# A change to a kernel

A Trainium2 kernel in raw Bass. Each change is traced through the code before it is run; then its result is given, and at the end why.

## The inputs

From the reference program:

~~~python
kernel_name = 'mk_rec_standalone_d1_rec_r8_7b5d07'
_drawn_inputs = setup_inputs
def setup_inputs(seed: int=0):
    np.random.seed(seed)
    _w = jnp.asarray
    def _rec_inputs():
        import jax
        import jax.numpy as jnp
        _rk = jax.random.key(seed)
        r_padded_embeddings = -0.000161372 + 0.999968 * jax.random.normal(jax.random.fold_in(_rk, 1), (512, 200, 128), jnp.float32)
        r_lengths = jax.random.randint(jax.random.fold_in(_rk, 2), (512,), 1, 200, jnp.int32)
        return (r_padded_embeddings, r_lengths)
    r_padded_embeddings, r_lengths = _rec_inputs()
    def _L0_rec_setup():
        import jax, jax.numpy as jnp
        import numpy as np
        LN_EPS = 1e-05
        key = jax.random.key(seed)
        k1, k2, k3 = jax.random.split(key, 3)
        B, L, D = (512, 200, 128)
        padded_embeddings = jax.random.normal(k1, (B, L, D), dtype=jnp.float32)
        lengths = jnp.maximum(jax.random.randint(k2, (B,), 0, L), 1).astype(jnp.int64)
        w_att = jax.random.normal(k3, (D,), dtype=jnp.float32) * (1.0 / np.sqrt(D))
        b_att = jnp.zeros((1,), dtype=jnp.float32)
        ln_gamma = jnp.ones((D,), dtype=jnp.float32)
        ln_beta = jnp.zeros((D,), dtype=jnp.float32)
        return {'padded_embeddings': padded_embeddings, 'lengths': lengths, 'w_att': w_att, 'b_att': b_att, 'ln_gamma': ln_gamma, 'ln_beta': ln_beta}
    _L0_rec_all = _L0_rec_setup()
    _L0_rec_in = {k: v for k, v in _L0_rec_all.items() if k in ('w_att', 'b_att', 'ln_gamma', 'ln_beta')}
    del _L0_rec_all
    return {'r_padded_embeddings': r_padded_embeddings, 'r_lengths': r_lengths, 'L0_rec_w_att': _L0_rec_in['w_att'], 'L0_rec_b_att': _L0_rec_in['b_att'], 'L0_rec_ln_gamma': _L0_rec_in['ln_gamma'], 'L0_rec_ln_beta': _L0_rec_in['ln_beta']}
def setup_inputs(seed=0):
    import zlib
    import numpy as np
    out = dict(_drawn_inputs(seed))
    spreads = {'L0_rec_ln_gamma': (1.0, 0.2), 'L0_rec_ln_beta': (0.0, 0.1)}
    factors = {}
    for name, (base, spread) in spreads.items():
        noise = np.random.default_rng([zlib.crc32(name.encode()), seed]).standard_normal(out[name].shape)
        drawn = base * np.exp(spread * noise) if base else spread * noise
        out[name] = jnp.asarray(drawn.astype(out[name].dtype))
    for name, factor in factors.items():
        out[name] = (out[name] * factor).astype(out[name].dtype)
    return out
~~~

## The kernel

This version passes the check below. Lines that stand in the diff are not repeated here, as marked.

~~~python
from contextlib import ExitStack
import concourse.bass as bass
from concourse import mybir
ALU = mybir.AluOpType
ACT = mybir.ActivationFunctionType
AX_X = mybir.AxisListType.X
F32 = mybir.dt.float32
I32 = mybir.dt.int32
P = 128
LN_EPS = 1e-5
MASKED = -3.0e38
def attention_pool_layernorm(nc, x, lengths, w_att, b_att, ln_gamma, ln_beta, out):
    B, L, D = x.shape
    SEGS = 8
    ROWS = L // SEGS
    TB = P // SEGS
    TILES = B // TB
    PB = 2 * TB
    GROUPS = P // PB
    SLOTS = 2 * GROUPS
    ROUNDS = TILES // SLOTS
    BUFS = 4
    QUAD = 32
    LAST, LAST_ROUND = TILES - 1, ROUNDS - 1
    LAST_PAIR = TILES // 2 - 1
# ... lines 26 to 44 stand in the diff
    len_tiles = lengths.rearrange("(t b) -> t b", b=TB)
    with ExitStack() as ctx:
        def sb(name, shape, dt=F32):
            return ctx.enter_context(nc.sbuf_tensor(name, shape, dt))
        def psum(name, shape):
            return ctx.enter_context(nc.psum_tensor(name, shape, F32))
# ... lines 51 to 60 stand in the diff
        len_i = sb("len_i", [TILES, TB], I32)
        len_f = sb("len_f", [TILES, TB])
        len_off = sb("len_off", [TILES, TB])
        len_end = sb("len_end", [TILES, TB])
        len_exp = sb("len_exp", [TILES, TB, SEGS])
        len_p = sb("len_p", [P, TILES])
# ... lines 67 to 75 stand in the diff
        neg_batch_max = sb("neg_batch_max", [P, 2, QUAD // SEGS])
        neg_max = sb("neg_max", [P, 2, QUAD])
        probs = sb("probs", [P, BUFS, ROWS])
        seg_sum = sb("seg_sum", [P, BUFS])
        weights = sb("weights", [P, BUFS, ROWS, PB])
        partial = sb("partial", [P, 2, D])
        raw = sb("raw", [P, ROUNDS, D])
        stats = sb("stats", [P, 6])
        mean_var = sb("mean_var", [P, 2])
        var = sb("var", [P, ROUNDS])
        eps_z2 = sb("eps_z2", [P, ROUNDS])
        std = sb("std", [P, ROUNDS])
# ... lines 88 to 103 stand in the diff
        setup_step = sem("setup_step")
# ... lines 105 to 112 stand in the diff
        masked_ready = sem("masked_ready")
        seg_max_ready = sem("seg_max_ready")
        turned_ready = sem("turned_ready")
        batch_max_ready = sem("batch_max_ready")
        neg_max_ready = sem("neg_max_ready")
        probs_ready = sem("probs_ready")
        weights_ready = sem("weights_ready")
        end_weights_ready = sem("end_weights_ready")
        tiles_summed = sem("tiles_summed")
        partial_copied = sem("partial_copied")
        raw_summed = sem("raw_summed")
        z_summed = sem("z_summed")
        raw_copied = sem("raw_copied")
        stats_ready = sem("stats_ready")
        mean_var_ready = sem("mean_var_ready")
        eps_z2_ready = sem("eps_z2_ready")
        std_ready = sem("std_ready")
        rstd_ready = sem("rstd_ready")
        var_ready = sem("var_ready")
        scaled_ready = sem("scaled_ready")
        result_ready = sem("result_ready")
# ... lines 134 to 155 stand in the diff
            sp.dma_start(out_rounds[:, LAST_ROUND, :], result[:, LAST_ROUND, :]).then_inc(out_written, 16)
            sp.wait_ge(out_written, 2 * 16)
        @block.gpsimd
        def _(pool):
            pool.memset(ident[:, :], 1.0).then_inc(select_step, 1)
            pool.memset(sel[:, :], 1.0).then_inc(select_step, 1)
            pool.wait_ge(select_step, 2)
            pool.affine_select(out=ident[:, :], in_=ident[:, :], compare_op=ALU.is_equal, fill=0.0, base=0,
                               pattern=[[-1, P]], channel_multiplier=1).then_inc(consts_made, 1)
            pool.affine_select(out=sel[:, :], in_=sel[:, :], compare_op=ALU.is_ge, fill=0.0, base=SEGS * TB,
                               pattern=[[-SEGS, 3 * TB]], channel_multiplier=1).then_inc(select_step, 1)
            pool.wait_ge(select_step, 3)
            pool.affine_select(out=sel[:, :], in_=sel[:, :], compare_op=ALU.is_ge, fill=0.0,
                               base=SEGS - 1 - SEGS * TB,
                               pattern=[[SEGS, 3 * TB]], channel_multiplier=-1).then_inc(consts_made, 1)
            pool.iota(pos[:, :], pattern=[[1, ROWS]], base=0, channel_multiplier=ROWS,
                      allow_small_or_imprecise_dtypes=True).then_inc(consts_made, 1)
            pool.iota(len_off[:, :], pattern=[[L, TB]], base=0, channel_multiplier=0,
                      allow_small_or_imprecise_dtypes=True).then_inc(consts_made, 1)
            pool.memset(seg_max[:, :, :], 0.0).then_inc(zeros_written, 1)
            for b in range(BUFS):
                other = (1 - b % 2) * TB
# ... lines 178 to 257 stand in the diff
                    act.wait_ge(mean_var_ready, ROUNDS)
                    variance = mean_var[:, 1:2]
                else:
                    act.wait_ge(var_ready, g + 1)
                    variance = var[:, g:g + 1]
                act.activation(std[:, g:g + 1], variance, ACT.Sqrt,
                               bias=eps_z2[:, g:g + 1]).then_inc(std_ready, 1)
# ... lines 265 to 317 stand in the diff
                dve.wait_ge(len_landed, 16)
                dve.tensor_copy(len_f[:, :], len_i[:, :]).then_inc(setup_step, 1)
                dve.wait_ge(setup_step, 2)
                dve.tensor_tensor(len_end[:, :], len_f[:, :], len_off[:, :], ALU.add).then_inc(setup_step, 1)
                dve.wait_ge(setup_step, 3)
                dve.tensor_copy(len_exp[:, :, :],
                                len_end[:, :].unsqueeze(2).to_broadcast([TILES, TB, SEGS])).then_inc(len_exp_ready, 1)
            def make_penalty():
                dve.wait_ge(len_p_ready, 1)
# ... lines 327 to 374 stand in the diff
                              ).then_inc(neg_max_ready, 1)
            CHAIN = (mask, segment_max, turn, across_segments, turn_back)
            def read_raw(g):
                dve.wait_ge(raw_summed, GROUPS * (g + 1))
                dve.bn_stats(stats[:, :], raw_ps[:, 0:D]).then_inc(stats_ready, 1)
# ... lines 380 to 388 stand in the diff
                dve.reciprocal(rstd[:, lo:hi], std[:, lo:hi]).then_inc(rstd_ready, 1)
# ... lines 390 to 432 stand in the diff
            dve.tensor_tensor(
                weights[:, b, DVE_SPREAD:ROWS, half * TB:(half + 1) * TB],
# ... lines 435 to 441 stand in the diff
            g = LAST_ROUND
# ... lines 443 to 449 stand in the diff
def kernel(**inputs):
    import numpy as _np
    import concourse.bacc as _bacc
    from concourse import mybir as _mybir
    from concourse.bass_utils import run_bass_kernel_spmd as _run
    nc = _bacc.Bacc("TRN2", target_bir_lowering=False, num_devices=1)
    arrays, args = {}, []
    for name in _INS:
        a = _np.ascontiguousarray(inputs[name])
        arrays[f"in_{name}_dram"] = a
        args.append(nc.dram_tensor(f"in_{name}_dram", a.shape, _mybir.dt.from_np(a.dtype), kind="ExternalInput").ap())
    B, _, D = inputs['r_padded_embeddings'].shape
    args.append(nc.dram_tensor("out_dram", (B, D), _mybir.dt.float32, kind="ExternalOutput").ap())
    attention_pool_layernorm(nc, *args)
    r = _run(nc, [arrays], core_ids=[0])
    return r.results[0]["out_dram"]
~~~

## The check

Each version is built for the chip and then run in the instruction-level simulator with its race detector on. The run must end, and the outputs must be finite and agree with the reference within bounds. A version can fail by a data race, a semaphore race, a deadlock, NaN or inf, wrong values, a read of memory that it has not written, or a refusal by the build. The simulator fills memory that was never written with NaN and refuses most reads of bytes that still belong to an earlier tile.

## Change 1, to the kernel above

~~~diff
--- before.py
+++ after.py
@@ -26,19 +26,33 @@
     FIRST_LOADS = ((0, 8), (8, 17), (17, ROWS))
     LOADS = ((0, ROWS),)
     LAST_LOADS = ((0, 8), (8, 17), (17, 22), (22, ROWS))
-    POOL_PARTS = (((3, 8), (8, 12)), ((3, 8), (8, 12)))
-    LAST_PARTS = ((3, 8), (8, 12))
+    POOL_PARTS = ((3, 8), (8, 12))
     POOL_FIRST, POOL_ROWS = 3, 9
     DVE_SPREAD = 9
-    def loads_of(t):
-        return FIRST_LOADS if t == 0 else LAST_LOADS if t == LAST else LOADS
-    def pool_parts(t):
-        return LAST_PARTS if t == LAST else POOL_PARTS[t % 2]
-    def load_with(t, j):
-        return [k for k, (lo, hi) in enumerate(loads_of(t)) if lo <= j < hi][0]
-    def dve_rows(t):
-        (lo, _), (_, hi) = pool_parts(t)[0], pool_parts(t)[-1]
-        return [j for j in range(ROWS) if not lo <= j < hi]
+    HEAD = 6
+    def tile(g, i):
+        return SLOTS * g + i
+    def pair_of(g, i):
+        return GROUPS * g + i // 2
+    def since(g, i, n):
+        return not isinstance(g, int) or tile(g, i) >= n
+    def is_first(g, i):
+        return isinstance(g, int) and tile(g, i) == 0
+    def is_last(g, i):
+        return isinstance(g, int) and tile(g, i) == LAST
+    def loads_of(g, i):
+        return FIRST_LOADS if is_first(g, i) else LAST_LOADS if is_last(g, i) else LOADS
+    def load_with(g, i, j):
+        return [k for k, (lo, hi) in enumerate(loads_of(g, i)) if lo <= j < hi][0]
+    DVE_ROWS = [j for j in range(ROWS) if not POOL_PARTS[0][0] <= j < POOL_PARTS[-1][1]]
+    def each_tile(eng, step):
+        for t in range(HEAD):
+            step(0, t)
+        with eng.Fori(0, LAST_ROUND) as g:
+            for i in range(HEAD, HEAD + SLOTS):
+                step(g, i)
+        for i in range(HEAD, SLOTS):
+            step(LAST_ROUND, i)
     assert L % SEGS == 0 and D == P and PB == 32 and TILES % SLOTS == 0 and SLOTS % BUFS == 0
     x_tiles = x.rearrange("(t b) (s j) d -> t (b s) (j d)", b=TB, s=SEGS)
     out_rounds = out.rearrange("(g p) d -> p g d", p=P)
@@ -51,10 +65,11 @@
         def sem(name):
             return ctx.enter_context(nc.semaphore(name))
         xs = [sb(f"x_slot{s}", [P, ROWS, D]) for s in range(SLOTS)]
+        ones = sb("ones", [1, P])
+        rows_in = sb("rows_in", [1, 3 * D + 1])
         w_rep = sb("w_rep", [P, D])
-        gamma_rep = sb("gamma_rep", [P, D])
-        beta_rep = sb("beta_rep", [P, D])
-        b_rep = sb("b_rep", [P, 1])
+        rest_rep = sb("rest_rep", [P, 2 * D + 1])
+        gamma_rep, beta_rep, b_rep = rest_rep[:, 0:D], rest_rep[:, D:2 * D], rest_rep[:, 2 * D:2 * D + 1]
         ident = sb("ident", [P, P])
         sel = sb("sel", [P, 3 * TB])
         fold = sb("fold", [P, PB])
@@ -67,9 +82,8 @@
         pos = sb("pos", [P, ROWS])
         is_pad = sb("is_pad", [P, TILES, ROWS])
         penalty = sb("penalty", [P, TILES, ROWS])
-        dve_prods = sb("dve_prods", [P, 2, ROWS, D])
+        dve_prods = sb("dve_prods", [P, 2, ROWS - POOL_ROWS, D])
         pool_prods = sb("pool_prods", [P, 2, POOL_ROWS, D])
-        scores = sb("scores", [P, BUFS, ROWS])
         masked = sb("masked", [P, BUFS, ROWS])
         seg_max = sb("seg_max", [P, 2, QUAD])
         turned = sb("turned", [P, 2, QUAD])
@@ -88,16 +102,18 @@
         rstd = sb("rstd", [P, ROUNDS])
         scaled = sb("scaled", [P, ROUNDS, D])
         result = sb("result", [P, ROUNDS, D])
-        w_ps = psum("w_ps", [P, 512])
-        len_ps = psum("len_ps", [P, 512])
+        vec_ps = psum("vec_ps", [P, 512])
+        w_ps, gamma_ps = vec_ps[:, 0:D], vec_ps[:, D:2 * D]
+        scores_bank = psum("scores_bank", [P, 512])
+        scores = scores_bank[:, 0:BUFS * ROWS].rearrange("p (b j) -> p b j", b=BUFS)
         partial_ps = [psum(f"partial_ps{k}", [P, 512]) for k in range(2)]
         raw_ps = psum("raw_ps", [P, 512])
         z_ps = psum("z_ps", [P, 512])
+        len_ps = psum("len_ps", [P, 512])
         w_landed = sem("w_landed")
         len_landed = sem("len_landed")
-        b_landed = sem("b_landed")
-        gamma_landed = sem("gamma_landed")
-        beta_landed = sem("beta_landed")
+        rest_landed = sem("rest_landed")
+        ones_made = sem("ones_made")
         select_step = sem("select_step")
         consts_made = sem("consts_made")
         zeros_written = sem("zeros_written")
@@ -105,8 +121,12 @@
         len_exp_ready = sem("len_exp_ready")
         len_p_ready = sem("len_p_ready")
         w_ps_ready = sem("w_ps_ready")
-        x_landed = [[sem(f"x_landed{s}_{k}") for k in range(max(len(loads_of(t)) for t in range(s, TILES, SLOTS)))]
-                    for s in range(SLOTS)]
+        w_rep_ready = sem("w_rep_ready")
+        rest_ps_ready = sem("rest_ps_ready")
+        rest_rep_ready = sem("rest_rep_ready")
+        x_landed = [sem(f"x_landed{s}") for s in range(SLOTS)]
+        x_first_landed = [sem(f"x_first_landed{k}") for k in range(1, len(FIRST_LOADS))]
+        x_end_landed = [sem(f"x_end_landed{k}") for k in range(1, len(LAST_LOADS))]
         dve_scores = sem("dve_scores")
         prods_ready = sem("prods_ready")
         act_scores = sem("act_scores")
@@ -134,22 +154,31 @@
         out_written = sem("out_written")
         def row_vector(v):
             return v.rearrange("(o d) -> o d", o=1)
-        def landed(t, k):
-            return x_landed[t % SLOTS][k]
-        def landings(t, k):
-            return 16 * sum(k < len(loads_of(u)) for u in range(t % SLOTS, t + 1, SLOTS))
-        def chain_of(t):
-            return t // 2 if t < LAST - 1 else LAST_PAIR + t - (LAST - 1)
+        def wait_landed(eng, g, i, k):
+            if k == 0:
+                eng.wait_ge(x_landed[i % SLOTS], 16 * (g + i // SLOTS + 1))
+            else:
+                eng.wait_ge((x_first_landed if is_first(g, i) else x_end_landed)[k - 1], 16)
+        def of_round(buf, g):
+            return buf[:, bass.ds(g, 1), :].rearrange("p o d -> p (o d)")
         block = ctx.enter_context(nc.Block())
         @block.sync
         def _(sp):
-            for t in range(TILES):
-                s = t % SLOTS
-                if t >= SLOTS:
-                    sp.wait_ge(tiles_summed, t - SLOTS + 1)
-                for k, (lo, hi) in enumerate(loads_of(t)):
+            def load(g, i):
+                s = i % SLOTS
+                for k, (lo, hi) in enumerate(loads_of(g, i)):
+                    landed = x_landed[s] if k == 0 else (x_first_landed if is_first(g, i) else x_end_landed)[k - 1]
                     sp.dma_start(xs[s][:, lo:hi, :].rearrange("p j d -> p (j d)"),
-                                 x_tiles[t, :, lo * D:hi * D]).then_inc(landed(t, k), 16)
+                                 x_tiles[tile(g, i), :, lo * D:hi * D]).then_inc(landed, 16)
+            for i in range(SLOTS):
+                load(0, i)
+            with sp.Fori(1, LAST_ROUND) as g:
+                for i in range(SLOTS):
+                    sp.wait_ge(tiles_summed, tile(g, i) - SLOTS + 1)
+                    load(g, i)
+            for i in range(SLOTS):
+                sp.wait_ge(tiles_summed, tile(LAST_ROUND, i) - SLOTS + 1)
+                load(LAST_ROUND, i)
             sp.wait_ge(result_ready, LAST_ROUND)
             sp.dma_start(out_rounds[:, 0:LAST_ROUND, :], result[:, 0:LAST_ROUND, :]).then_inc(out_written, 16)
             sp.wait_ge(result_ready, ROUNDS)
@@ -178,80 +207,87 @@
                 pool.memset(weights[:, b, :, other:other + TB], 0.0).then_inc(zeros_written, 1)
             pool.wait_ge(consts_made, 4)
             pool.wait_ge(zeros_written, 1 + BUFS)
-            pool.wait_ge(w_landed, 16)
-            def multiply(t):
-                if t >= 2:
-                    pool.wait_ge(act_scores, t - 1)
-                for lo, hi in pool_parts(t):
-                    k = load_with(t, lo)
-                    assert k == load_with(t, hi - 1)
-                    pool.wait_ge(landed(t, k), landings(t, k))
-                    pool.tensor_tensor(pool_prods[:, t % 2, lo - POOL_FIRST:hi - POOL_FIRST, :],
-                                       xs[t % SLOTS][:, lo:hi, :],
+            pool.wait_ge(w_rep_ready, 1)
+            def multiply(g, i):
+                if since(g, i, 2):
+                    pool.wait_ge(act_scores, tile(g, i) - 1)
+                waited = -1
+                for lo, hi in POOL_PARTS:
+                    k = load_with(g, i, hi - 1)
+                    if k > waited:
+                        wait_landed(pool, g, i, k)
+                        waited = k
+                    pool.tensor_tensor(pool_prods[:, i % 2, lo - POOL_FIRST:hi - POOL_FIRST, :],
+                                       xs[i % SLOTS][:, lo:hi, :],
                                        w_rep[:, :].unsqueeze(1).to_broadcast([P, hi - lo, D]),
                                        ALU.mult).then_inc(prods_ready, 1)
-            def spread(t, lo=0, hi=ROWS):
-                b, half = t % BUFS, t % 2
-                pool.wait_ge(probs_ready, t + 1)
-                if t >= BUFS:
-                    pool.wait_ge(tiles_summed, t - BUFS + 1)
+            def spread(g, i, lo=0, hi=ROWS):
+                b, half = i % BUFS, i % 2
+                pool.wait_ge(probs_ready, tile(g, i) + 1)
+                if since(g, i, BUFS):
+                    pool.wait_ge(tiles_summed, tile(g, i) - BUFS + 1)
                 pool.tensor_tensor(
                     weights[:, b, lo:hi, half * TB:(half + 1) * TB],
                     probs[:, b, lo:hi].unsqueeze(2).to_broadcast([P, hi - lo, TB]),
                     sel[:, TB:2 * TB].unsqueeze(1).to_broadcast([P, hi - lo, TB]),
                     ALU.mult).then_inc(weights_ready, 1)
-            for t in range(TILES):
-                multiply(t)
-                if t >= 2:
-                    spread(t - 2)
-            spread(LAST - 1)
-            spread(LAST, lo=0, hi=DVE_SPREAD)
+            def step(g, i):
+                multiply(g, i)
+                if since(g, i, 2):
+                    spread(g, i - 2)
+            each_tile(pool, step)
+            spread(LAST_ROUND, SLOTS - 2)
+            spread(LAST_ROUND, SLOTS - 1, lo=0, hi=DVE_SPREAD)
         @block.scalar
         def _(act):
-            act.dma_start(w_rep[:, :], row_vector(w_att).broadcast_to([P, D])).then_inc(w_landed, 16)
+            act.dma_start(rows_in[:, 0:D], row_vector(w_att)).then_inc(w_landed, 16)
             act.dma_start(len_i[:, :], len_tiles).then_inc(len_landed, 16)
-            act.dma_start(b_rep[:, :], row_vector(b_att).broadcast_to([P, 1])).then_inc(b_landed, 16)
-            act.wait_ge(w_landed, 16)
-            act.copy(w_ps[:, 0:D], w_rep[:, :]).then_inc(w_ps_ready, 1)
-            act.dma_start(gamma_rep[:, :], row_vector(ln_gamma).broadcast_to([P, D])).then_inc(gamma_landed, 16)
-            act.dma_start(beta_rep[:, :], row_vector(ln_beta).broadcast_to([P, D])).then_inc(beta_landed, 16)
-            def sum_row(t, j):
-                prods = pool_prods[:, t % 2, j - POOL_FIRST, :]
-                done = act.activation(prods, prods, ACT.Copy, accum_out=scores[:, t % BUFS, j:j + 1])
-                if j == pool_parts(t)[-1][1] - 1:
+            act.dma_start(rows_in[:, D:2 * D], row_vector(ln_gamma)).then_inc(rest_landed, 16)
+            act.dma_start(rows_in[:, 2 * D:3 * D], row_vector(ln_beta)).then_inc(rest_landed, 16)
+            act.dma_start(rows_in[:, 3 * D:3 * D + 1], row_vector(b_att)).then_inc(rest_landed, 16)
+            act.wait_ge(w_ps_ready, 1)
+            act.copy(w_rep[:, :], w_ps).then_inc(w_rep_ready, 1)
+            act.wait_ge(rest_ps_ready, 1)
+            act.copy(rest_rep[:, :], vec_ps[:, D:3 * D + 1]).then_inc(rest_rep_ready, 1)
+            def sum_row(g, i, j):
+                prods = pool_prods[:, i % 2, j - POOL_FIRST, :]
+                done = act.activation(prods, prods, ACT.Copy, accum_out=scores[:, i % BUFS, j:j + 1])
+                if j == POOL_PARTS[-1][1] - 1:
                     done.then_inc(act_scores, 1)
-            def exponentials(t):
-                b, c = t % BUFS, chain_of(t)
-                if t >= BUFS:
-                    act.wait_ge(z_summed, (t - BUFS) // 2 + 1)
-                act.wait_ge(neg_max_ready, c + 1)
-                act.activation(probs[:, b, :], masked[:, b, :], ACT.Exp, bias=neg_max[:, t // 2 % 2, t % 2:t % 2 + 1],
+            def exponentials(g, i, chain):
+                b = i % BUFS
+                if since(g, i, BUFS):
+                    act.wait_ge(z_summed, pair_of(g, i) - 1)
+                act.wait_ge(neg_max_ready, chain + 1)
+                act.activation(probs[:, b, :], masked[:, b, :], ACT.Exp, bias=neg_max[:, i // 2 % 2, i % 2:i % 2 + 1],
                                accum_out=seg_sum[:, b:b + 1]).then_inc(probs_ready, 1)
-            def copy_partial(pair):
-                act.wait_ge(tiles_summed, 2 * pair + 2)
-                act.copy(partial[:, pair % 2, :], partial_ps[pair % 2][:, 0:D]).then_inc(partial_copied, 1)
+            def copy_partial(g, i):
+                half = i // 2 % 2
+                act.wait_ge(tiles_summed, tile(g, i) + 2)
+                act.copy(partial[:, half, :], partial_ps[half][:, 0:D]).then_inc(partial_copied, 1)
             def square_z(g):
                 act.wait_ge(z_summed, GROUPS * (g + 1))
-                act.activation(eps_z2[:, g:g + 1], z_ps[:, 0:1], ACT.Square,
+                act.activation(eps_z2[:, bass.ds(g, 1)], z_ps[:, 0:1], ACT.Square,
                                scale=LN_EPS ** 0.5).then_inc(eps_z2_ready, 1)
-            for t in range(TILES):
-                if t >= BUFS:
-                    act.wait_ge(masked_ready, chain_of(t - BUFS) + 1)
-                for n, (lo, hi) in enumerate(pool_parts(t)):
-                    act.wait_ge(prods_ready, 2 * t + n + 1)
+            def step(g, i):
+                if since(g, i, BUFS):
+                    act.wait_ge(masked_ready, pair_of(g, i) - 1)
+                for n, (lo, hi) in enumerate(POOL_PARTS):
+                    act.wait_ge(prods_ready, 2 * tile(g, i) + n + 1)
                     for j in range(lo, hi):
-                        sum_row(t, j)
-                    if n == 0 and t == LAST:
-                        exponentials(t - 1)
-                    elif n == 0 and t >= 2 and t % 2 == 0:
-                        exponentials(t - 2)
-                        exponentials(t - 1)
-                if t >= 4 and t % 2 == 0:
-                    copy_partial((t - 4) // 2)
-                if t >= SLOTS and t % SLOTS == 3:
-                    square_z(t // SLOTS - 1)
-            copy_partial(LAST_PAIR - 1)
-            exponentials(LAST)
+                        sum_row(g, i, j)
+                    if n == 0 and is_last(g, i):
+                        exponentials(g, i - 1, LAST_PAIR)
+                    elif n == 0 and since(g, i, 2) and i % 2 == 0:
+                        exponentials(g, i - 2, pair_of(g, i) - 1)
+                        exponentials(g, i - 1, pair_of(g, i) - 1)
+                if since(g, i, 4) and i % 2 == 0:
+                    copy_partial(g, i - 4)
+                if since(g, i, SLOTS) and i % SLOTS == 3:
+                    square_z(g + i // SLOTS - 1)
+            each_tile(act, step)
+            copy_partial(LAST_ROUND, SLOTS - 4)
+            exponentials(LAST_ROUND, SLOTS - 1, LAST_PAIR + 1)
             def deviation(g):
                 act.wait_ge(eps_z2_ready, g + 1)
                 if g == LAST_ROUND:
@@ -265,53 +301,61 @@
             for g in range(LAST_ROUND):
                 deviation(g)
             square_z(LAST_ROUND)
-            copy_partial(LAST_PAIR)
+            copy_partial(LAST_ROUND, SLOTS - 2)
             deviation(LAST_ROUND)
         @block.tensor
         def _(pe):
+            pe.wait_ge(ones_made, 1)
+            pe.wait_ge(w_landed, 16)
+            pe.matmul(w_ps, ones[:, :], rows_in[:, 0:D], start=True, stop=True).then_inc(w_ps_ready, 1)
+            pe.wait_ge(rest_landed, 3 * 16)
+            pe.matmul(vec_ps[:, D:3 * D + 1], ones[:, :], rows_in[:, D:3 * D + 1],
+                      start=True, stop=True).then_inc(rest_ps_ready, 1)
             pe.wait_ge(consts_made, 4)
             pe.wait_ge(len_exp_ready, 1)
             pe.matmul(len_ps[:, 0:TILES], len_exp[:, :, :].rearrange("t b s -> t (b s)"),
                       ident[0:TILES, 0:TILES], start=True, stop=True).then_inc(len_p_ready, 1)
-            def weighted_sums(t):
-                half, b, pair = t % 2, t % BUFS, t // 2
-                if half == 0 and pair >= 2:
-                    pe.wait_ge(partial_copied, pair - 1)
-                pe.wait_ge(weights_ready, t + 1)
+            def weighted_sums(g, i):
+                half, b = i % 2, i % BUFS
+                into = partial_ps[i // 2 % 2]
+                if half == 0 and since(g, i, BUFS):
+                    pe.wait_ge(partial_copied, pair_of(g, i) - 1)
+                pe.wait_ge(weights_ready, tile(g, i) + 1)
                 for j in range(ROWS):
-                    if t == LAST and j == DVE_SPREAD:
+                    if is_last(g, i) and j == DVE_SPREAD:
                         pe.wait_ge(end_weights_ready, 1)
                     m = half * ROWS + j
                     q = m % GROUPS
-                    done = pe.matmul(partial_ps[pair % 2][PB * q:PB * (q + 1), 0:D], weights[:, b, j, :],
-                                     xs[t % SLOTS][:, j, :],
+                    done = pe.matmul(into[PB * q:PB * (q + 1), 0:D], weights[:, b, j, :],
+                                     xs[i % SLOTS][:, j, :],
                                      start=(m < GROUPS), stop=(m >= 2 * ROWS - GROUPS))
                 done.then_inc(tiles_summed, 1)
-            def sum_z(pair):
-                q, b = pair % GROUPS, 2 * pair % BUFS
+            def sum_z(g, i):
+                q, b = i // 2 % GROUPS, i % BUFS
                 rows = slice(PB * q, PB * (q + 1))
-                if q == 0 and pair:
-                    pe.wait_ge(eps_z2_ready, pair // GROUPS)
-                pe.wait_ge(probs_ready, 2 * pair + 2)
+                if q == 0 and since(g, i, SLOTS):
+                    pe.wait_ge(eps_z2_ready, g + i // SLOTS)
+                pe.wait_ge(probs_ready, tile(g, i) + 2)
                 pe.matmul(z_ps[rows, 0:1], sel[:, TB:3 * TB], seg_sum[:, b:b + 1], start=True, stop=False)
                 pe.matmul(z_ps[rows, 0:1], sel[:, 0:2 * TB], seg_sum[:, b + 1:b + 2],
                           start=False, stop=True).then_inc(z_summed, 1)
-            def fold_groups(pair):
-                q = pair % GROUPS
-                if q == 0 and pair:
-                    pe.wait_ge(raw_copied, pair // GROUPS)
-                pe.wait_ge(partial_copied, pair + 1)
-                pe.matmul(raw_ps[PB * q:PB * (q + 1), 0:D], fold[:, :], partial[:, pair % 2, :],
+            def fold_groups(g, i):
+                q = i // 2 % GROUPS
+                if q == 0 and since(g, i, SLOTS):
+                    pe.wait_ge(raw_copied, g + i // SLOTS)
+                pe.wait_ge(partial_copied, pair_of(g, i) + 1)
+                pe.matmul(raw_ps[PB * q:PB * (q + 1), 0:D], fold[:, :], partial[:, i // 2 % 2, :],
                           start=True, stop=True).then_inc(raw_summed, 1)
-            for t in range(TILES):
-                if t == LAST:
-                    sum_z(LAST_PAIR)
-                weighted_sums(t)
-                if t % 2 == 1 and t < LAST:
-                    sum_z(t // 2)
-                if t % 2 == 0 and t:
-                    fold_groups(t // 2 - 1)
-            fold_groups(LAST_PAIR)
+            def step(g, i):
+                if is_last(g, i):
+                    sum_z(g, i - 1)
+                weighted_sums(g, i)
+                if i % 2 == 1 and not is_last(g, i):
+                    sum_z(g, i - 1)
+                if i % 2 == 0 and since(g, i, 2):
+                    fold_groups(g, i - 2)
+            each_tile(pe, step)
+            fold_groups(LAST_ROUND, SLOTS - 2)
         @block.vector
         def _(dve):
             def expand_lengths():
@@ -327,48 +371,47 @@
                 dve.tensor_copy(len_p[:, :], len_ps[:, 0:TILES]).then_inc(setup_step, 1)
                 dve.wait_ge(setup_step, 4)
                 dve.tensor_tensor(is_pad[:, :, :], pos[:, :].unsqueeze(1).to_broadcast([P, TILES, ROWS]),
-                                  len_p[:, :].unsqueeze(2).to_broadcast([P, TILES, ROWS]),
+                                  len_ps[:, 0:TILES].unsqueeze(2).to_broadcast([P, TILES, ROWS]),
                                   ALU.is_ge).then_inc(setup_step, 1)
                 dve.wait_ge(setup_step, 5)
-                dve.wait_ge(b_landed, 16)
-                dve.tensor_scalar(penalty[:, :, :], is_pad[:, :, :], MASKED, b_rep[:, 0:1],
+                dve.wait_ge(rest_rep_ready, 1)
+                dve.tensor_scalar(penalty[:, :, :], is_pad[:, :, :], MASKED, b_rep,
                                   ALU.mult, ALU.add).then_inc(setup_step, 1)
                 dve.wait_ge(setup_step, 6)
-            def score_rows(t, lo, hi):
-                rows = dve_rows(t)
-                waited = {load_with(t, j) for j in rows[:lo]}
-                for i, j in list(enumerate(rows))[lo:hi]:
-                    k = load_with(t, j)
-                    if k not in waited:
-                        dve.wait_ge(landed(t, k), landings(t, k))
-                        waited.add(k)
-                    done = dve.tensor_tensor_reduce(dve_prods[:, t % 2, i, :], xs[t % SLOTS][:, j, :],
-                                                    w_ps[:, 0:D], 1.0, 0.0, ALU.mult, ALU.add,
-                                                    scores[:, t % BUFS, j:j + 1])
-                    if j == rows[-1]:
+            def score_rows(g, i, lo, hi):
+                waited = max([load_with(g, i, j) for j in DVE_ROWS[:lo]], default=-1)
+                for n, j in list(enumerate(DVE_ROWS))[lo:hi]:
+                    k = load_with(g, i, j)
+                    if k > waited:
+                        wait_landed(dve, g, i, k)
+                        waited = k
+                    done = dve.tensor_tensor_reduce(dve_prods[:, i % 2, n, :], xs[i % SLOTS][:, j, :],
+                                                    w_ps, 1.0, 0.0, ALU.mult, ALU.add,
+                                                    scores[:, i % BUFS, j:j + 1])
+                    if j == DVE_ROWS[-1]:
                         done.then_inc(dve_scores, 1)
-            def mask(c, t, n):
-                b = t % BUFS
-                dve.wait_ge(dve_scores, t + n)
-                dve.wait_ge(act_scores, t + n)
-                dve.tensor_tensor(masked[:, b:b + n, :], scores[:, b:b + n, :], penalty[:, t:t + n, :],
+            def mask(c, g, i, n):
+                b = i % BUFS
+                dve.wait_ge(dve_scores, tile(g, i) + n)
+                dve.wait_ge(act_scores, tile(g, i) + n)
+                dve.tensor_tensor(masked[:, b:b + n, :], scores[:, b:b + n, :], penalty[:, bass.ds(tile(g, i), n), :],
                                   ALU.add).then_inc(masked_ready, 1)
-            def segment_max(c, t, n):
-                b, h, v = t % BUFS, t % 2, t // 2 % 2
+            def segment_max(c, g, i, n):
+                b, h, v = i % BUFS, i % 2, i // 2 % 2
                 dve.wait_ge(masked_ready, c + 1)
                 dve.tensor_reduce(seg_max[:, v, h:h + n], masked[:, b:b + n, :], AX_X,
                                   ALU.max).then_inc(seg_max_ready, 1)
-            def turn(c, t, n):
-                v = t // 2 % 2
+            def turn(c, g, i, n):
+                v = i // 2 % 2
                 dve.wait_ge(seg_max_ready, c + 1)
                 dve.transpose(turned[:, v, :], seg_max[:, v, :]).then_inc(turned_ready, 1)
-            def across_segments(c, t, n):
-                v = t // 2 % 2
+            def across_segments(c, g, i, n):
+                v = i // 2 % 2
                 dve.wait_ge(turned_ready, c + 1)
                 dve.tensor_reduce(neg_batch_max[:, v, :], turned[:, v, :].rearrange("p (b s) -> p b s", s=SEGS),
                                   AX_X, ALU.max, negate=True).then_inc(batch_max_ready, 1)
-            def turn_back(c, t, n):
-                v = t // 2 % 2
+            def turn_back(c, g, i, n):
+                v = i // 2 % 2
                 dve.wait_ge(batch_max_ready, c + 1)
                 dve.transpose(neg_max[:, v, :].rearrange("p (b s) -> p b s", s=SEGS),
                               neg_batch_max[:, v, :].unsqueeze(2).to_broadcast([P, QUAD // SEGS, SEGS])
@@ -380,9 +423,9 @@
             def moments(g):
                 dve.wait_ge(stats_ready, g + 1)
                 dve.bn_aggr(mean_var[:, :], stats[:, :]).then_inc(mean_var_ready, 1)
-            def centre(g, r):
+            def centre(g, r, gamma):
                 dve.wait_ge(mean_var_ready, g + 1)
-                dve.scalar_tensor_tensor(scaled[:, g, :], r, mean_var[:, 0:1], gamma_rep[:, :],
+                dve.scalar_tensor_tensor(of_round(scaled, g), r, mean_var[:, 0:1], gamma,
                                          ALU.subtract, ALU.mult).then_inc(scaled_ready, 1)
             def reciprocals(lo, hi):
                 dve.wait_ge(std_ready, hi)
@@ -390,43 +433,43 @@
             def normalise(g):
                 dve.wait_ge(rstd_ready, 1 if g < LAST_ROUND else 2)
                 dve.wait_ge(scaled_ready, g + 1)
-                dve.scalar_tensor_tensor(result[:, g, :], scaled[:, g, :], rstd[:, g:g + 1], beta_rep[:, :],
+                dve.scalar_tensor_tensor(result[:, g, :], scaled[:, g, :], rstd[:, g:g + 1], beta_rep,
                                          ALU.mult, ALU.add).then_inc(result_ready, 1)
+            dve.memset(ones[:, :], 1.0).then_inc(ones_made, 1)
             dve.wait_ge(consts_made, 4)
             dve.tensor_reduce(fold[:, :], ident[:, :].rearrange("p (q c) -> p c q", q=GROUPS), AX_X,
                               ALU.add).then_inc(setup_step, 1)
             dve.wait_ge(w_ps_ready, 1)
-            score_rows(0, 0, ROWS)
-            expand_lengths()
-            score_rows(1, 0, ROWS)
-            make_penalty()
-            dve.wait_ge(zeros_written, 1)
             CHAIN_AT = 5
-            for t in range(2, TILES):
+            def step(g, i):
                 links = ()
-                if t == LAST:
-                    links, first, n = CHAIN, t - 1, 1
-                elif t % 2 == 0:
-                    links, first, n = CHAIN, t - 2, 2
-                score_rows(t, 0, CHAIN_AT)
-                for i, link in enumerate(links):
-                    link(chain_of(first), first, n)
-                    score_rows(t, CHAIN_AT + i, CHAIN_AT + i + 1)
-                g, s = t // SLOTS - 1, t % SLOTS
-                score_rows(t, CHAIN_AT + len(links), ROWS - 2)
-                if g >= 0 and s == 4:
-                    read_raw(g)
-                    dve.tensor_copy(raw[:, g, :], raw_ps[:, 0:D]).then_inc(raw_copied, 1)
-                if g >= 0 and s == 5:
-                    moments(g)
-                if g >= 0 and s == 6:
-                    dve.wait_ge(mean_var_ready, g + 1)
-                    dve.tensor_copy(var[:, g:g + 1], mean_var[:, 1:2]).then_inc(var_ready, 1)
-                    dve.wait_ge(raw_copied, g + 1)
-                    dve.wait_ge(gamma_landed, 16)
-                    centre(g, raw[:, g, :])
+                if is_last(g, i):
+                    links, c, first, n = CHAIN, LAST_PAIR, i - 1, 1
+                elif i % 2 == 0 and since(g, i, 2):
+                    links, c, first, n = CHAIN, pair_of(g, i) - 1, i - 2, 2
+                score_rows(g, i, 0, CHAIN_AT)
+                for m, link in enumerate(links):
+                    link(c, g, first, n)
+                    score_rows(g, i, CHAIN_AT + m, CHAIN_AT + m + 1)
+                done, s = g + i // SLOTS - 1, i % SLOTS
+                score_rows(g, i, CHAIN_AT + len(links), ROWS)
+                if since(g, i, SLOTS) and s == 4:
+                    read_raw(done)
+                    dve.tensor_copy(of_round(raw, done), raw_ps[:, 0:D]).then_inc(raw_copied, 1)
+                if since(g, i, SLOTS) and s == 5:
+                    moments(done)
+                    dve.wait_ge(mean_var_ready, done + 1)
+                    dve.tensor_copy(var[:, bass.ds(done, 1)], mean_var[:, 1:2]).then_inc(var_ready, 1)
+                    dve.wait_ge(raw_copied, done + 1)
+                    centre(done, of_round(raw, done), gamma_ps)
+                if isinstance(g, int) and tile(g, i) == 0:
+                    expand_lengths()
+                if isinstance(g, int) and tile(g, i) == 1:
+                    make_penalty()
+                    dve.wait_ge(zeros_written, 1)
+            each_tile(dve, step)
             for link in CHAIN:
-                link(chain_of(LAST), LAST, 1)
+                link(LAST_PAIR + 1, LAST_ROUND, SLOTS - 1, 1)
             dve.wait_ge(probs_ready, TILES)
             dve.wait_ge(tiles_summed, LAST - BUFS + 1)
             b, half = LAST % BUFS, LAST % 2
@@ -435,7 +478,6 @@
                 probs[:, b, DVE_SPREAD:ROWS].unsqueeze(2).to_broadcast([P, ROWS - DVE_SPREAD, TB]),
                 sel[:, TB:2 * TB].unsqueeze(1).to_broadcast([P, ROWS - DVE_SPREAD, TB]),
                 ALU.mult).then_inc(end_weights_ready, 1)
-            dve.wait_ge(beta_landed, 16)
             reciprocals(0, LAST_ROUND)
             for g in range(LAST_ROUND):
                 normalise(g)
@@ -443,7 +485,7 @@
             read_raw(g)
             moments(g)
             dve.wait_ge(scaled_ready, LAST_ROUND)
-            centre(g, raw_ps[:, 0:D])
+            centre(g, raw_ps[:, 0:D], gamma_rep)
             reciprocals(g, ROUNDS)
             normalise(g)
 _INS = ['r_padded_embeddings', 'r_lengths', 'L0_rec_w_att', 'L0_rec_b_att', 'L0_rec_ln_gamma', 'L0_rec_ln_beta']
~~~

### Trace

1. Hunks in order.
   - Constants and `each_tile`: tile index becomes `(g, i)` with `tile = 8g + i`; six peeled tiles, a register loop, two tail tiles; POOL rows fixed at 3..11.
   - SBUF: `ones`, `rows_in`, `rest_rep` added; `dve_prods` shrinks; `scores` leaves SBUF.
   - PSUM: `vec_ps` holds `w_ps` (columns 0..127), `gamma_ps` (128..255) and the rest up to 384; `scores_bank` holds `scores`; `len_ps` moves.
   - Semaphores: `rest_landed`, `ones_made`, `w_rep_ready`, `rest_ps_ready`, `rest_rep_ready`; `x_landed` split.
   - SP, Pool, ACT, PE, DVE bodies recast on `(g, i)`; vectors broadcast by a K=1 matmul; `is_pad` reads `len_ps`; var and centre move to s == 5.

2. Loop coverage. TILES=32, SLOTS=8, ROUNDS=4, LAST_ROUND=3. The head gives tiles 0..5; `Fori(0, 3)` with i=6..13 gives 6..13, 14..21, 22..29; the tail gives 30 and 31. Every tile occurs once. SP loads 0..7, then rounds 1 and 2 in its loop, then 24..31. Complete.

3. Does `since` answer True wrongly for a register `g`? It matters for `since(g, i, SLOTS)` at tiles 6 and 7. The uses are guarded: `square_z` at i=11, `sum_z` with q==0 at i=8, `fold_groups` with q==0 at i=8, DVE at i=12 and i=13. All have tile at least 8. The BUFS uses get i-2=4 at the lowest. Closed.

4. Counts. Load wait `16 * (g + i // SLOTS + 1)`: tile 13 in trip 0 uses slot 5 and waits 32, its second load. Tile 31 waits 64 on slot 7, and `x_end_landed` for pieces 1..3. Tile 0 uses `x_first_landed` for pieces 1, 2. Slot reuse is gated by `tiles_summed >= tile - 7`, which follows the DVE and Pool waits for the previous tile through scores, probs and weights, so a later increment cannot meet an earlier wait.

5. Pair counts. `pair_of(g, i) - 1` at tile 12 is 5, equal to the old `(12 - 4) // 2 + 1`. Chains: tile 30 runs chain 14, tile 31 runs `LAST_PAIR` = 15 for tile 30, and the end runs 16 for tile 31; the old `chain_of` gives the same. `copy_partial(3, 4)` waits for 30, which is pair 14. `done` at i=12, g=2 is 2. These agree.

6. Can the loops deadlock? PE `sum_z` for tile 8 waits `eps_z2_ready >= 1`, which ACT gives at tile 11 after `z_summed >= 4`, met by pairs 0..3. At tile 10 ACT's exponentials for 8 and 9 need `z_summed` 3. That closes. At startup DVE issues `ones_made` first, PE then makes `w_ps`, ACT copies `w_rep`, Pool starts. No cycle.

7. Initialisation. `rows_in` columns 128..384 are written by three DMAs, and PE waits `rest_landed >= 48`, all of them. `b_rep` is read after `rest_rep_ready`. `gamma_ps` and `beta_rep` are read later on DVE, past that same wait in `make_penalty`. `len_ps` is read after `len_p_ready`. All written first.

8. Operand rules. `tensor_tensor_reduce` has x in SBUF and `w_ps` in PSUM: one PSUM tensor input. `mask` has `scores` in PSUM and `penalty` in SBUF. `centre` takes `gamma_ps` with `raw` in SBUF, and for the last round `raw_ps` with `gamma_rep` in SBUF. `is_pad` has `pos` in SBUF. No instruction has two PSUM tensor inputs, and PSUM writes are fp32. Pool reads `w_rep` in SBUF. Output 257 columns fits one bank. Seven psum tensors of 2 KiB fit eight banks. SBUF change: `dve_prods` drops from 25600 to 16384 bytes per partition, so space shrinks overall.

9. Accumulation bits in `vec_ps`: two closed groups, both `start=True`, disjoint columns. The second clears bits, not data, so `w_ps` values survive.

10. Is each bank used by one engine at a time? Take `scores_bank`. `scores` for four buffers takes 400 bytes of one 2 KiB bank on all 128 partitions. DVE writes it through `scores[:, i % BUFS, j:j + 1]` in `tensor_tensor_reduce`; ACT writes it through `accum_out=scores[:, i % BUFS, j:j + 1]` in `sum_row`. Byte overlap is absent: DVE writes rows 0..2 and 12..24, ACT rows 3..11.

11. What orders the two engines? ACT waits `masked_ready >= pair_of - 1` and `prods_ready`. DVE's `score_rows` waits only for the load. For tile 0, DVE writes row 0 onward once piece 0 has landed and `w_ps_ready` is set; ACT sums rows 3..7 when Pool posts product 1. Neither waits for the other's scores until `mask`, which needs `act_scores` and `dve_scores` of both tiles. In the steady state ACT sums its nine rows of tile t while DVE scores its sixteen of a neighbouring tile. The page on PSUM in the Trainium skill says that two of TensorE, ScalarE and VectorE on the same bank and 32-partition quadrant collide even at disjoint columns, raise an error, and mostly drop colliding ScalarE or VectorE writes. No semaphore forbids that here.

12. The same question for `vec_ps`. After `w_ps_ready`, ACT runs `act.copy(w_rep[:, :], w_ps)` and DVE reads `w_ps` in every score. PE's second matmul into columns 128..384 waits only for `rest_landed`, so it may write the bank while ACT or DVE reads it. The two readers also meet: ACT copies `w_rep` and `rest_rep` from the bank with no order against DVE's reads in tiles 0 and 1. Before the change, `w_ps` had one write by ACT and then only DVE reads.

13. Remaining places. `partial_ps`, `raw_ps` and `z_ps` keep handshakes that pass the whole bank between engines (`partial_copied`, `raw_copied`, `eps_z2_ready`). `mean_var` is read by var and centre on DVE before the next `bn_aggr` on DVE. `var` is read by ACT after `var_ready`. Nothing new there.

14. Weighing. Index arithmetic, waits and operand forms close. The bank sharing does not: in `vec_ps` PE can write against ACT and DVE reads at start, and in `scores_bank` ACT and DVE writes run with no order throughout. The bytes are disjoint, so a byte-level view would pass, while a bank-level view fails. The forecast is a PSUM bank conflict, with a pass remaining possible if only byte overlaps are tested.

Verdict before the run: it fails with a data race (chance of passing: 42 in 100).

### Result

The version failed with a data race.

~~~text
PsumBankConflict: PSUM bank conflict (core 0): DVE READ(vec_ps) and the earlier Activation READ(vec_ps) both use PSUM bank 0, partitions 0-31, and nothing orders them: the earlier instruction is Activation instruction #6 and engine DVE is only synchronized with Activation instructions through #0.
Prior Instruction I-347 : ACT TensorCopy wait:S[w_ps_ready]>=1 out=[dt.float32@w_rep_set:[[128, 128], [1, 128]]] in=[dt.float32@vec_ps_set:[[512, 128], [1, 128]]]  update:S[w_rep_ready]++1
Current Instruction I-1230 : DVE TENSOR_TENSOR_REDUCE wait:S[x_landed0]>=16 out=[dt.float32@dve_prods_set:[[4096, 128], [1, 128]], dt.float32@scores_bank_set:[[512, 128], [1, 1]]] in=[dt.float32@x_slot0_set:[[3200, 128], [1, 128]], dt.float32@vec_ps_set:[[512, 128], [1, 128]], 0, 1] isa_opcode=174 verify=True op_name=TENSOR_TENSOR_REDUCE rd1_en=True subdim=0 shape=CustomDveShape.TTSS imm2=0.0 row=1 perf_max=0 stateful=False 
~~~

## Trying a fix

Step 12 found the reported fault: Activation's I-347 copy and DVE's I-1230 both read vec_ps, bank 0, unordered. It needs PE's second write after w_rep_ready and DVE's reads after rest_rep_ready. Steps 10 and 11 name the same slip in scores_bank; SBUF scores remove it.

~~~diff
--- before.py
+++ after.py
@@ -85,4 +85,5 @@
         dve_prods = sb("dve_prods", [P, 2, ROWS - POOL_ROWS, D])
         pool_prods = sb("pool_prods", [P, 2, POOL_ROWS, D])
+        scores = sb("scores", [P, BUFS, ROWS])
         masked = sb("masked", [P, BUFS, ROWS])
         seg_max = sb("seg_max", [P, 2, QUAD])
@@ -105,6 +106,4 @@
         vec_ps = psum("vec_ps", [P, 512])
         w_ps, gamma_ps = vec_ps[:, 0:D], vec_ps[:, D:2 * D]
-        scores_bank = psum("scores_bank", [P, 512])
-        scores = scores_bank[:, 0:BUFS * ROWS].rearrange("p (b j) -> p b j", b=BUFS)
         partial_ps = [psum(f"partial_ps{k}", [P, 512]) for k in range(2)]
         raw_ps = psum("raw_ps", [P, 512])
@@ -310,4 +309,5 @@
             pe.matmul(w_ps, ones[:, :], rows_in[:, 0:D], start=True, stop=True).then_inc(w_ps_ready, 1)
             pe.wait_ge(rest_landed, 3 * 16)
+            pe.wait_ge(w_rep_ready, 1)
             pe.matmul(vec_ps[:, D:3 * D + 1], ones[:, :], rows_in[:, D:3 * D + 1],
                       start=True, stop=True).then_inc(rest_ps_ready, 1)
@@ -440,5 +440,5 @@
             dve.tensor_reduce(fold[:, :], ident[:, :].rearrange("p (q c) -> p c q", q=GROUPS), AX_X,
                               ALU.add).then_inc(setup_step, 1)
-            dve.wait_ge(w_ps_ready, 1)
+            dve.wait_ge(rest_rep_ready, 1)
             CHAIN_AT = 5
             def step(g, i):
~~~

The vec_ps bank now passes PE, ACT, PE, ACT, DVE, each step behind a semaphore, and afterwards only DVE reads it. The added waits close no cycle, because neither ACT copy needs Pool or a score. The scores take 400 bytes per partition against 9216 freed in dve_prods. The main remaining risk is a fault in the register loops that the early stop hid; the recounted waits make a pass likely. Chance of passing: 85 in 100.

The patched version passed the check.

The run confirms that the patched version passes; the patch was not run on a chip. The three repairs ran together, so moving `scores` back and each added wait are not proven alone. The patch cures the fault. It gives up `scores` in PSUM and the overlap of DVE's first scores with the landing of gamma, beta and `b_att`. The freed bank could hold those columns and keep that overlap, if DVE's first scores then wait for `w_rep_ready`; that form was not run.

## Why change 1 failed

The deciding rule, in the message and in the Trainium skill's PSUM page, is that two engines on one bank and 32-partition quadrant must be ordered, two reads included. Before the change, ACT wrote `w_ps`, its `w_ps_ready` released DVE, and afterwards only DVE touched that bank; `scores` lay in SBUF.

On a chip, overlapping accesses of this kind do harm: the PSUM page measured error 1004 and wrong data for ScalarE reads against VectorE reads. Whether the named pair overlaps in time was not run; ACT and DVE writing `scores_bank` throughout would likely overlap.

The trace in hindsight. Step 12 decided it with "The two readers also meet", under the bank rule that step 11 states. Step 14's "The bytes are disjoint" holds for the pairs that step 14 lists. The reported pair is not among them: both engines read columns 0 to 127 of `vec_ps`, the same bytes, and two reads of the same bytes are no byte-level race. The result settles step 14's doubt: the checker tests banks, not only bytes. Step 12's PE write against ACT or DVE reads and step 11's conflict in `scores_bank` are not named by the message, so the runs neither confirm nor refute them. The patched version has neither: `scores` is in SBUF, PE's second matmul waits for `w_rep_ready`, and DVE's scores wait for `rest_rep_ready`.

To carry over. When a change moves an operand into PSUM or packs several into one bank, list every engine that reads or writes that bank. For each pair of accesses by different engines on the same 32-partition quadrant, find the waits that order them, two readers included.
